# A change to a kernel

A Trainium2 kernel in raw Bass. Each change is traced through the code before it is run; then its result is given, and at the end why.

## The inputs

From the reference program:

~~~python
kernel_name = 'mk_xattn_ffn_d2_seqx_r8_0e7dd9'
~~~

The reference program's inputs, by name, type and shape:

~~~text
x: float32 [4, 256, 256]
ctx_1024: float32 [4, 256, 128]
L0_xattn_in_proj_w: float32 [256, 128]
L0_xattn_conv_w: float32 [256, 1, 4]
L0_xattn_conv_b: float32 [256]
L0_xattn_x_proj_w: float32 [40, 256]
L0_xattn_dt_proj_w: float32 [256, 8]
L0_xattn_dt_proj_b: float32 [256]
L0_xattn_A_log: float32 [256, 16]
L0_xattn_D: float32 [256]
L0_ffn_W_up: float32 [16, 448, 256]
L0_ffn_W_gate: float32 [16, 448, 256]
L0_ffn_W_down: float32 [16, 256, 448]
L0_ffn_gate_inp: float32 [16, 256]
L1_xattn_in_proj_w: float32 [256, 128]
L1_xattn_conv_w: float32 [256, 4]
L1_xattn_conv_b: float32 [256]
L1_xattn_x_proj_w: float32 [40, 256]
L1_xattn_dt_proj_w: float32 [256, 8]
L1_xattn_dt_proj_b: float32 [256]
L1_xattn_A_log: float32 [256, 16]
L1_xattn_D: float32 [256]
L1_ffn_w_gate: float32 [256, 64]
L1_ffn_w_shared_up: float32 [256, 128]
L1_ffn_w_shared_down: float32 [64, 256]
L1_ffn_w_up: float32 [64, 256, 64]
L1_ffn_w_down: float32 [64, 32, 256]
~~~

## The kernel

This version passes the check below. Parts that the changes do not touch are left out, as marked.

~~~python
from contextlib import ExitStack
import concourse.bass as bass
from concourse import mybir
ALU = mybir.AluOpType
ACT = mybir.ActivationFunctionType
F32 = mybir.dt.float32
F32R = mybir.dt.float32r
BF16 = mybir.dt.bfloat16
AX_X = mybir.AxisListType.X
P = 128
BANK = 512
class Stage:
    def __init__(self, sem):
        self.sem, self.n = sem, 0
    def mark(self, ins, by=1):
        ins.then_inc(self.sem, by)
        self.n += by
        return self.n
def build(nc, x, ctxT, in_projT, ssm_par, x_projT, dt_projT, gate0T, up0T, down0T,
          gate1T, sh_upT, sh_down, grp1, ident_in, sel3_in, tri_in, sel64_in, steps_in, out):
    NL = 2
    B, L = 4, 256
    TOK = B * L
    TT = TOK // P
    C = x.shape[1]
    KC = C // P
    DI = in_projT.shape[2]
    ND = DI // P
    NS = 16
    DR = dt_projT.shape[1]
    HALF = TOK // 2
# ... lines 32 to 41 left out
    RING = 2
# ... lines 43 to 48 left out
    with ExitStack() as ctx:
        def sb(name, shape, dt=F32):
            return ctx.enter_context(nc.sbuf_tensor(name, shape, dt))
        def sem(name):
            return ctx.enter_context(nc.semaphore(name))
        ps = ctx.enter_context(nc.psum_tensor("ps", [P, 8, BANK], F32))
        ident = sb("ident", [P, P])
# ... lines 56 to 58 left out
        xs = sb("xs", [P, TT, C])
        ctx_sb = sb("ctx_sb", [P, TOK])
        inp = sb("inp", [P, NL, DI])
        par = sb("par", [P, NL, ND, 8])
        hpar = sb("hpar", [P, NL, ND, 8])
        alog = sb("alog", [P, NL, ND, NS])
        xpr = sb("xpr", [P, NL, ND, P])
        dtp_w = sb("dtp_w", [DR, NL, DI])
# ... lines 67 to 70 left out
        delta = sb("delta", [P, ND, TOK])
        bc3 = sb("bc3", [P, TOK], BF16)
        negA = sb("negA", [P, NL, ND, NS])
        diagD = sb("diagD", [P, ND, P])
        dtlo = sb("dtlo", [DR, TOK])
        t0 = sb("t0", [P, ND, TOK])
        t1 = sb("t1", [P, ND, TOK])
        dA = sb("dA", [P, RING, ND, HALF])
        dBu = sb("dBu", [P, RING, ND, HALF])
        hs = sb("hs", [P, RING, ND, HALF])
        hC = sb("hC", [P, RING, ND, HALF])
        xn_rows = hs[:, :, :, :].rearrange("p r d t -> p (r d t)").rearrange("p (j c) -> p j c", c=C)
        Csb = sb("Csb", [P, RING, HALF])
        Bsb = sb("Bsb", [P, RING, HALF])
        stats = sb("stats", [P, TT, 6])
        mv = sb("mv", [P, TT, 2])
# ... lines 87 to 92 stand in the diff
        r1 = sb("r1", [P, TT, E1])
        r2 = sb("r2", [P, TT, E1])
        rsum = sb("rsum", [P, TT])
        need = sb("need", [P, TT])
        first1 = sb("first1", [P, TT, E1])
        first0 = sb("first0", [P, TT, E0])
# ... lines 99 to 119 left out
        zero = ysb[:, 0, :]
        gb = [t.rearrange("p (j c) -> p j c", c=C) for t in
              (dA[:, :, :, :].rearrange("p r d t -> p (r d t)"), big, hC[:, :, :, :].rearrange("p r d t -> p (r d t)"),
               delta[:, :, :].rearrange("p d t -> p (d t)"))]
        xd = nc.dram_tensor("xd", ((NB + 1 + RING) * P, C), F32, kind="Internal").ap()
        yd = nc.dram_tensor("yd", (NB * P, C), F32, kind="Internal").ap()
        GR = 4
        GN = grp1.shape[2]
        with (nc.sbuf_tensor("ug0", [P, WR, KC, 2 * H0], F32) as ug0, nc.sbuf_tensor("dn0", [HP, WR, HK, C], F32) as dn0,
# ... lines 129 to 139 stand in the diff
        s_y = [sem(f"s_y{i}") for i in range(RING)]
        s_gk = [sem(f"s_gk{k}") for k in range(TOPK0 - 1)]
        s_gj = [sem(f"s_gj{j}") for j in range(TT)]
        s_scat = [sem(f"s_scat{k}") for k in range(TOPK0)]
# ... lines 144 to 146 left out
        pe_s, act_s, dve_s, pool_s = Stage(sem("pe_s")), Stage(sem("act_s")), Stage(sem("dve_s")), Stage(sem("pool_s"))
        b_ready, c_ready = sem("b_ready"), sem("c_ready")
        da_ready, csb_ready = sem("da_ready"), sem("csb_ready")
        dbu_done, scan_done = sem("dbu_done"), sem("scan_done")
# ... lines 151 to 158 left out
        g_g, g_v, g_w, g_th, g_p, g_q, g_h, g_dn, g_hhi, g_hlo, g_whi, g_wlo = (sem(f"g_{n}") for n in
            ("g", "v", "w", "th", "p", "q", "h", "dn", "hhi", "hlo", "whi", "wlo"))
        block = ctx.enter_context(nc.Block())
        x_t = x.rearrange("(j p) c -> p j c", p=P)
# ... lines 163 to 175 stand in the diff
        POOL = places("zero zr0 nr0_0 nr0_1 y1 zr1 nr1_0 nr1_1 xlo1_0 xlo1_1")
        def has(i, c):
            return not isinstance(i, int) or 0 <= BODY * i + c < NB
        def nth(i, c):
# ... lines 180 to 184 left out
        def bodies(eng, body):
            for h in range(2):
                first = h * BODIES // 2
                with eng.Fori(first, first + BODIES // 2) as i:
                    body(i, h, (i - first) * BSTEP)
            with eng.Fori(BODIES, (SLOTS - LEAD) // BODY) as i:
# ... lines 191 to 199 stand in the diff
            sp.dma_start(ident[:, :], ident_in).then_inc(s_in[2], 16)
            sp.dma_start(sel3[:, :], sel3_in).then_inc(s_in[2], 16)
            sp.dma_start(xs[:, :, :], x_t).then_inc(s_in[3], 16)
            sp.dma_start(tri[:, :, :], tri_in).then_inc(s_in[4], 16)
            sp.dma_start(sel64[:, :], sel64_in).then_inc(s_in[4], 16)
            sp.dma_start(gate0[:, :, :], gate0T).then_inc(s_in[4], 16)
            sp.dma_start(gate1[:, :, :], gate1T).then_inc(s_in[4], 16)
            sp.dma_start(shu[:, :, :], sh_upT).then_inc(s_in[4], 16)
            sp.dma_start(shd[:, :], sh_down).then_inc(s_in[4], 16)
            sp.dma_start(steps[:, :], steps_in).then_inc(s_in[5], 16)
            sp.wait_ge(dve_s.sem, DVE["zero"])
            sp.dma_start(xd.rearrange("(b p) c -> p b c", p=P), zero[:, :].unsqueeze(1).to_broadcast([P, NB + 1 + RING, C])).then_inc(s_zero, 16)
            def load_expert(e, q):
                sp.dma_start(ug0[:, q, :, :], up0T[bass.ds(e, 1), :, :, :].rearrange("o p k n -> (o p) k n")).then_inc(s_w[q], 16)
                sp.dma_start(dn0[:, q, :, :], down0T[bass.ds(e, 1), :, :, :].rearrange("o p k n -> (o p) k n")).then_inc(s_w[q], 16)
            for q in range(WR):
                load_expert(q, q)
            sp.dma_start(yd.rearrange("(b p) c -> p b c", p=P), zero[:, :].unsqueeze(1).to_broadcast([P, NB, C])).then_inc(s_zero, 16)
            for q in range(WR):
                sp.wait_ge(s_w[q], 32)
                sp.sem_inc(w_loaded, 1)
            sp.wait_ge(dve_s.sem, DVE["blocks0"])
            for k in range(TOPK0):
                sp.wait_ge(s_scat[k], TT * 16)
                sp.sem_inc(ranks_in, 1)
            def next_expert(i, q):
                e = i * WR + q
                sp.wait_ge(dn_done, sp.value_load(end_i[0:1, bass.ds(e - WR, 1)], min_val=1, max_val=NB + 1))
                load_expert(e, q)
                sp.wait_ge(s_w[q], i * 32 + 32)
                sp.sem_inc(w_loaded, 1)
            with sp.Fori(1, E0 // WR) as i:
# ... lines 232 to 235 left out
            sp.wait_ge(dn_done, NB + 1)
            for q in range(GR):
                sp.dma_start(g1w[:, q, :], grp1[q]).then_inc(s_g1[q], 16)
            with sp.Fori(1, NG // GR) as i:
                for q in range(GR):
                    sp.wait_ge(g_wlo, i * GR + q - GR + 1)
                    sp.dma_start(g1w[:, q, :], grp1[bass.ds(i * GR + q, 1), :, :].rearrange("o p n -> (o p) n")).then_inc(s_g1[q], 16)
            for h in range(2):
                tiles = slice(h * TT // 2, (h + 1) * TT // 2)
                sp.wait_ge(dve_s.sem, DVE[f"out{h}"])
                sp.dma_start(out_t[:, tiles, :], xs[:, tiles, :]).then_inc(s_store, 16)
            sp.wait_ge(s_store, 32)
        @block.tensor
        def _(pe):
# ... lines 250 to 274 stand in the diff
                for d in range(ND):
                    ins = pe.matmul(ps[:, 7, :], xpr[:, 1, d, :], u[:, d, h * HALF:(h + 1) * HALF],
                                    start=(d == 0), stop=(d == ND - 1))
                mark(ins, f"xdbl1_{h}")
            def dtp1(d, h):
                before = ("xdbl1_1", "v1_0_0", "v1_0_1", "v1_1_0")[2 * d + h]
                pe.wait_ge(act_s.sem, AC[before])
                mark(pe.matmul(ps[:, 7, :], dtp_w[:, 1, d * P:(d + 1) * P], xb[0:DR, h * HALF:(h + 1) * HALF],
                               start=True, stop=True), f"dtp1_{d}_{h}")
            def rep(h, n, q, S):
                rhs = bc3[:, h * HALF:(h + 1) * HALF]
                pe.wait_ge(dbu_done, S + 1)
# ... lines 287 to 291 left out
            def ysum(h, q, S):
                pe.wait_ge(hc_done, S + RING + 1)
                for d in range(ND):
                    ins = pe.matmul(ps[:, 2 * h + d, :], ident[:, :], hC[:, q, d, :],
# ... lines 296 to 304 stand in the diff
                                        u[:, d, h * HALF:(h + 1) * HALF], start=True, stop=True)
                    mark(ins, f"y_init{h}")
                for h in range(2):
                    base = h * NS
# ... lines 309 to 317 left out
                mark(pe.matmul(ps[0:1, 4, 0:1], ident[:, 0:1], ident[:, 0:1], start=True, stop=True), "y_all0")
            def transpose_in(k):
                for h in range(2):
                    pe.wait_ge(dve_s.sem, DVE[f"yz{k}_{h}"])
                    for j in range(h * TT // 2, (h + 1) * TT // 2):
                        for d in range(ND):
                            ins = pe.transpose(ps[:, 4 + j // 2, (j % 2) * C + d * P:(j % 2) * C + (d + 1) * P],
                                               t0[:, d, j * P:(j + 1) * P], ident[:, :])
                    mark(ins, f"yT{k}_{h}")
                for h in range(2):
                    pe.wait_ge(dve_s.sem, DVE[f"xn{k}_{h}"])
# ... lines 329 to 334 left out
            def logits(k, gate, E):
                pe.wait_ge(s_in[4], 6 * 16)
                for h in range(2):
                    pe.wait_ge(act_s.sem, AC[f"xnT{k}_{h}"])
# ... lines 339 to 389 left out
            def rep1(i, h, n, item):
                m, is_c = item // 2, item % 2
                pe.wait_ge(bc_sb, i * (2 * BSTEP) + item + 1)
                pe.matmul(ps[:, 7, :], sel3[:, bass.ds(n + m + NS * is_c, 1)].to_broadcast([P, P]),
                          bc3[:, h * HALF:(h + 1) * HALF], start=True, stop=True).then_inc(bc_ps, 1)
# ... lines 395 to 409 left out
            def ffn0():
# ... lines 411 to 415 left out
                pe.wait_ge(dve_s.sem, DVE["blocks0"])
                pe.wait_ge(act_s.sem, AC["xin1"])
                pe.sem_inc(dn_done, 1)
# ... lines 419 to 437 left out
            def shared_down1():
                for h in range(2):
                    pe.wait_ge(dve_s.sem, DVE[f"sh_h{h}"])
                    for t in range(4):
                        j = 4 * h + t
                        ins = pe.matmul(ps[:, j // 2, (j % 2) * C:(j % 2 + 1) * C], hT[0:P // 2, h, t * P:(t + 1) * P],
                                        shd[:, :], start=(j % 2 == 0), stop=True, skip_group_check=True)
                    mark(ins, f"sh_dn{h}")
# ... lines 446 to 465 left out
            def down1(q, h, n):
                pe.wait_ge(g_hlo, n)
                for t in range(4):
                    j = 4 * h + t
                    ins = parts(ps[:, j // 2, (j % 2) * C:(j % 2 + 1) * C], h_hi, h_lo, w_hi, w_lo,
                                [((slice(None), h, slice(t * P, (t + 1) * P)),
                                  (slice(None), q % RING, slice(4 * P, 4 * P + C)))], False)
                ins.then_inc(g_dn, 1)
            def ffn1():
                pe.wait_ge(pool_s.sem, POOL["xlo1_1"])
                pe.wait_ge(dve_s.sem, DVE["wlo1_1"])
# ... lines 477 to 489 left out
            def earlier(k, E):
                pe.wait_ge(dve_s.sem, DVE[f"sel{k}"])
# ... lines 492 to 494 left out
                        ins = pe.matmul(ps[:, 5, j * E:(j + 1) * E], tri[:, 0 if i == j else 1, :], mk[:, i * E:(i + 1) * E],
                                        start=(i == 0), stop=(i == j))
                if k == 0:
                    for i in range(TT):
# ... lines 499 to 544 stand in the diff
                    with act.Fori(0, NS // RING) as j:
                        for q in range(RING):
                            n = j * RING + q
                            S = n + base
                            act.wait_ge(scan_done, S + 1)
# ... lines 550 to 552 left out
                            act.activation(Csb[:, q, :], ps[:, 6 + q, :], ACT.Copy).then_inc(csb_ready, 1)
            def decay(k, h, n, q):
                for d in range(ND):
                    ins = act.activation(
                        dA[:, q, d, :].rearrange("p (b l) -> p b l", b=2)[:, :, 1:L],
# ... lines 558 to 567 stand in the diff
                    mark(act.activation(xnT[:, :, h * HALF:(h + 1) * HALF], ps[:, 2 * h:2 * h + 2, :], ACT.Copy), f"xnT{k}_{h}")
            act.wait_ge(s_in[1], 48)
# ... lines 570 to 576 stand in the diff
            mixer0()
            take_xn(0)
            act.wait_ge(dve_s.sem, DVE["lsub0"])
            mark(act.activation(r0[:, :, :].rearrange("p j e -> p (j e)")[:, 0:TT * E0],
                                r1[:, :, :].rearrange("p j e -> p (j e)")[:, 0:TT * E0], ACT.Exp), "ex0")
            def take_xin1():
                act.wait_ge(pe_s.sem, PE["xin1"])
                mark(act.activation(t0[:, :, :].rearrange("p d (h t) -> p (d h) t", h=2), ps[:, 0:4, :], ACT.Copy), "xin1")
            def tanh_u1(d):
                act.wait_ge(dve_s.sem, DVE[f"conv1_{d}"])
                mark(act.activation(t1[:, d, :], u[:, d, :], ACT.Tanh), f"th_u1_{d}")
            def take_xdbl1(h):
                act.wait_ge(pe_s.sem, PE[f"xdbl1_{h}"])
                mark(act.activation(xb[:, h * HALF:(h + 1) * HALF], ps[:, 7, :], ACT.Copy), f"xdbl1_{h}")
            def take_dtp1(d, h):
                act.wait_ge(pe_s.sem, PE[f"dtp1_{d}_{h}"])
                mark(act.activation(delta[:, d, h * HALF:(h + 1) * HALF], ps[:, 7, :], ACT.Identity,
                                    bias=par[:, 1, d, 5:6]), f"v1_{d}_{h}")
            def exp1(d):
                act.wait_ge(act_s.sem, AC[f"v1_{d}_1"])
                mark(act.activation(t1[:, d, :], delta[:, d, :], ACT.Abs), f"abs1_{d}")
                act.wait_ge(act_s.sem, AC[f"abs1_{d}"])
                mark(act.activation(t0[:, d, :], t1[:, d, :], ACT.Exp, scale=-1.0), f"e1_{d}")
            def ln1():
                act.wait_ge(act_s.sem, AC["e1_1"])
                mark(act.activation(t1[:, :, :], t0[:, :, :], ACT.Ln, bias=1.0), "ln1")
            def y_start1(d):
                act.wait_ge(dve_s.sem, DVE["bc1"])
                act.wait_ge(pe_s.sem, PE["dtp1_1_1"])
# ... lines 606 to 610 left out
            def gate(i, c):
# ... lines 612 to 616 left out
                act.activation(th[:, c % 2, 0:H0], ps[:, 2 + c % 2, 0:H0], ACT.Tanh, scale=0.5).then_inc(th_done, 1)
            def take_xT(i, c):
# ... lines 619 to 623 left out
                act.activation(xdT[:, c % 2, :, :].rearrange("p k t -> p (k t)"), ps[:, 6, 0:C], ACT.Copy).then_inc(xdT_ready, 1)
                load_rows(i, c + RING)
            def take_hT(i, c):
# ... lines 627 to 631 left out
                act.activation(hT[0:HP, c % 2, :], ps[0:HP, 4, :], ACT.Copy).then_inc(hT_ready, 1)
            def take_y(i, c):
# ... lines 634 to 637 left out
                act.activation(ysb[:, c % 2, :], ps[:, 5, 0:C], ACT.Copy).then_inc(y_evac, 1)
                act.wait_ge(y_evac, nth(i, c) + 2)
                act.dma_start(yd[bass.ds(nth(i, c) * P, P), :], ysb[:, c % 2, :]).then_inc(s_y[c % 2], 16)
            def take_bc(i, item):
# ... lines 642 to 648 left out
                act.activation((Csb if is_c else Bsb)[:, m % 2, :], ps[:, 7, :], ACT.Copy).then_inc(bc_sb, 1)
# ... lines 650 to 673 left out
            act.sem_inc(bc_sb, 1)
            act.sem_inc(y_evac, 1)
            for q in range(RING):
                act.sem_inc(s_y[q], 16)
            act.wait_ge(dve_s.sem, DVE["blocks0"])
# ... lines 679 to 690 left out
            act.wait_ge(dve_s.sem, DVE["delta1"])
# ... lines 692 to 697 left out
            act.sem_inc(y_evac, 2)
            def weights_hi(i, q, free=None):
                act.wait_ge(s_g1[q], i * 16 + 16)
                if free is not None:
                    act.wait_ge(g_dn, free)
                act.activation(selr[:, q % RING, :], sel64[:, bass.ds((i * GR + q) * P, P)], ACT.Copy)
                act.activation(w_hi[:, q % RING, :], g1w[:, q, :], ACT.Copy).then_inc(g_whi, 1)
# ... lines 705 to 711 stand in the diff
                act.wait_ge(act_s.sem, AC[f"xnT1_{h}"])
                mark(act.activation(x_hi[:, :, t], xnT[:, :, t], ACT.Copy), f"xhi1_{h}")
            for h in range(2):
                act.wait_ge(pe_s.sem, PE[f"logit1_{h}"])
                mark(act.activation(r0[:, 4 * h:4 * h + 4, :].rearrange("p j e -> p (j e)"), ps[:, 4 + h, 0:4 * E1],
                                    ACT.Exp, scale=-1.0), f"ex1_{h}")
            for h in range(2):
                act.wait_ge(pe_s.sem, PE[f"sh_up{h}"])
                mark(act.activation(th[P // 2:P, h, :], ps[P // 2:P, 6 + h, :], ACT.Tanh, scale=0.5), f"sh_th{h}")
            for h in range(2):
                act.wait_ge(pe_s.sem, PE[f"wT1_{h}"])
                mark(act.activation(w_of[:, h * HALF:(h + 1) * HALF], ps[:, 6 + h, :], ACT.Copy), f"whi1_{h}")
            def half_group(h, n):
                act.wait_ge(g_g, n + 1)
                act.wait_ge(g_p, n + 1)
                act.activation(th[:, h, :], ps[:, 4, :], ACT.Tanh, scale=0.5).then_inc(g_th, 1)
# ... lines 728 to 730 left out
                act.activation(h_hi[:, h, :], hT[:, h, :], ACT.Copy).then_inc(g_hhi, 1)
# ... lines 732 to 747 left out
        def _(pool):
# ... lines 749 to 753 left out
            pool.memset(first1[:, :, :], 1.0).then_inc(pool_s.sem, 1)
            pool.sem_inc(hc_done, RING)
            def rstd_of(stat, tiles=slice(0, TT)):
                pool.wait_ge(dve_s.sem, DVE[stat])
                pool.tensor_tensor(rstd[:, tiles], mv[:, tiles, 1], expo[:, tiles], ALU.pow).then_inc(pool_s.sem, 1)
# ... lines 759 to 762 left out
            with pool.Fori(0, STEPS // RING) as i:
                for q in range(RING):
                    S = i * RING + q
                    pool.wait_ge(scan_done, S + RING + 1)
# ... lines 767 to 771 left out
            pool.wait_ge(dve_s.sem, DVE["slots0"])
# ... lines 773 to 777 left out
            pool.sem_inc(hc1, RING)
            pool.wait_ge(act_s.sem, AC["y1_1"])
# ... lines 780 to 790 left out
            pool.sem_inc(pool_s.sem, 1)
            stored = [pool.value_load(end_g[0:1, e:e + 1], min_val=3, max_val=NB + 3) for e in range(E0 - TOPK0, E0 - 1)]
            for k in range(TOPK0):
                pool.wait_ge(y_evac, stored[k] if k < TOPK0 - 1 else NB + 3)
                pool.sem_inc(rows_stored, 1)
# ... lines 796 to 801 left out
            for h in range(2):
                rstd_of(f"nstat1_{h}", slice(4 * h, 4 * h + 4))
            for h in range(2):
                t = slice(h * HALF, (h + 1) * HALF)
                pool.wait_ge(act_s.sem, AC[f"xhi1_{h}"])
                pool.tensor_tensor(x_lo[:, :, t], xnT[:, :, t], x_hi[:, :, t].bitcast(F32), ALU.subtract).then_inc(pool_s.sem, 1)
            with pool.Fori(0, NG // GR) as i:
                for q in range(GR):
                    pool.wait_ge(g_whi, i * GR + q + 1)
                    pool.tensor_tensor(w_lo[:, q % RING, :], g1w[:, q, :], w_hi[:, q % RING, :].bitcast(F32), ALU.subtract).then_inc(g_wlo, 1)
        @block.vector
        def _(dve):
            dch = Stage(sem("dch"))
            def link(ins):
                dch.mark(ins)
                dve.wait_ge(dch.sem, dch.n)
            def mark(ins, name, wait=False):
                assert DVE[name] == dve_s.n + 1, name
# ... lines 820 to 870 stand in the diff
                    ins = dve.scalar_tensor_tensor(u[:, d, :], t1[:, d, :], 1.0, u[:, d, :], ALU.add, ALU.mult)
                mark(ins, "u1")
            def split_bc1():
                dve.wait_ge(act_s.sem, AC["xdbl1_1"])
                r = y1[:, 1, :]
                link(dve.tensor_copy(bc3[:, :], xb))
                link(dve.tensor_tensor(r[64:P], xb[64:P], bc3[64:P, :], ALU.subtract))
                link(dve.tensor_copy(bc3[64:P, :], r[64:P]))
                mark(dve.tensor_tensor(bc3[96:P, :], r[96:P], bc3[96:P, :], ALU.subtract), "bc1")
            def w1(d):
                dve.wait_ge(act_s.sem, AC[f"e1_{d}"])
                link(dve.tensor_scalar(du[:, d, :], t0[:, d, :], 1.0, None, ALU.add))
                mark(dve.scalar_tensor_tensor(du[:, d, :], du[:, d, :], 1.0, t0[:, d, :], ALU.subtract, ALU.subtract), f"w1_{d}", True)
            def delta1():
                dve.wait_ge(act_s.sem, AC["ln1"])
                link(dve.tensor_tensor(t1[:, :, :], t1[:, :, :], du[:, :, :], ALU.subtract))
# ... lines 887 to 906 stand in the diff
            def scan(q):
                return dve.tensor_tensor_scan(hs[:, q, :, :].rearrange("p a b -> p (a b)"),
                                              dA[:, q, :, :].rearrange("p a b -> p (a b)"),
                                              dBu[:, q, :, :].rearrange("p a b -> p (a b)"), 0.0, ALU.mult, ALU.add)
            def mixer0():
                for h in range(2):
                    base = h * NS
                    with dve.Fori(0, NS // RING) as j:
                        for q in range(RING):
                            S = j * RING + q + base
                            dve.wait_ge(b_ready, S + 1)
                            drive(h, q, ps[:, 4 + q, :]).then_inc(dbu_done, 1)
                            dve.wait_ge(da_ready, S + 1)
                            dve.wait_ge(dbu_done, S + RING + 1)
                            dve.wait_ge(hc_done, S + 1)
                            scan(q).then_inc(scan_done, 1)
            def norm_stats(name, tiles, seen=0):
                for j in tiles[seen:]:
                    ins = dve.bn_stats(stats[:, j, :], xs[:, j, :])
                link(ins)
                for j in tiles:
                    ins = dve.bn_aggr(mv[:, j, :], stats[:, j, :])
# ... lines 929 to 960 stand in the diff
                    t = slice(h * HALF, (h + 1) * HALF)
                    link(dve.tensor_tensor(y1[:, :, t], y1[:, :, t], t0[:, :, t], ALU.mult))
                    dve.wait_ge(act_s.sem, AC[f"zth1_{h}"])
                    mark(dve.scalar_tensor_tensor(t0[:, :, t], t1[:, :, t], 1.0, y1[:, :, t], ALU.add, ALU.mult), f"yz1_{h}")
            def norm_out(k):
                xf = xs[:, :, :].rearrange("p j c -> p (j c)")
                for h in range(2):
                    part = xf[:, h * 2 * BANK:(h + 1) * 2 * BANK]
                    dve.wait_ge(pe_s.sem, PE[f"yT{k}_{h}"])
                    link(dve.tensor_tensor(part, part, ps[:, 4 + 2 * h:6 + 2 * h, :].rearrange("p h t -> p (h t)"), ALU.add))
                    norm_stats(f"nstat{k}_{h}", range(4 * h, 4 * h + 4))
                for h in range(2):
                    dve.wait_ge(pool_s.sem, POOL[f"nr{k}_{h}"])
                    for j in range(4 * h, 4 * h + 4):
                        ins = dve.tensor_scalar(xn_rows[:, j, :], xs[:, j, :], mv[:, j, 0:1],
                                                rstd[:, j:j + 1], ALU.subtract, ALU.mult)
                    mark(ins, f"xn{k}_{h}")
# ... lines 978 to 981 left out
            def pick(score, E, top, tiles=slice(0, TT)):
# ... lines 983 to 991 left out
                at = slice(tiles.start * E, tiles.stop * E)
                link(dve.tensor_tensor_scan(flat(r0, E)[:, at], flat(first0 if E == E0 else first1, E)[:, at],
                                            flat(r1, E)[:, at], 0.0, ALU.mult, ALU.add))
                link(dve.tensor_scalar(need[:, tiles], need[:, tiles], -1.0, float(top), ALU.mult, ALU.add))
# ... lines 996 to 1002 stand in the diff
            dve.wait_ge(pe_s.sem, PE["logit0_1"])
            l0 = by_e(lg, E0)
            link(dve.tensor_copy(flat(lg, E0).rearrange("p (h n) -> p h n", h=2), ps[:, 4:6, 0:TT // 2 * E0]))
            pick(l0, E0, TOPK0)
            mark(dve.tensor_tensor(by_e(r1, E0), l0, top8[:, :, 0:1].to_broadcast([P, TT, E0]), ALU.subtract), "lsub0")
# ... lines 1008 to 1016 left out
            dve.wait_ge(s_in[5], 16)
            link(dve.tensor_tensor_scan(rank, flat(first0, E0), flat(r2, E0), 0.0, ALU.mult, ALU.add))
            link(dve.tensor_tensor(sel, over_k(rank), ks.unsqueeze(2).to_broadcast([P, TOPK0, NE]), ALU.is_equal))
            link(dve.tensor_tensor(sel, sel, over_k(flat(r2, E0)), ALU.mult))
            dve.wait_ge(pe_s.sem, PE["pos0"])
# ... lines 1022 to 1025 left out
            link(dve.tensor_tensor_scan(endb[:, :], first1[:, 0, 1:1 + E0], nblk[:, :], 0.0, ALU.mult, ALU.add))
            link(dve.tensor_tensor(startb[:, :], endb[:, :], nblk[:, :], ALU.subtract))
# ... lines 1028 to 1054 left out
            dve.wait_ge(act_s.sem, AC["ex0"])
# ... lines 1056 to 1061 left out
            for s in (dbu1, scan1):
                dve.sem_inc(s, RING)
# ... lines 1064 to 1111 left out
            for h in range(2):
                tiles = slice(4 * h, 4 * h + 4)
                dve.wait_ge(act_s.sem, AC[f"ex1_{h}"])
# ... lines 1115 to 1122 left out
            for h in range(2):
                dve.wait_ge(act_s.sem, AC[f"sh_th{h}"])
                link(dve.scalar_tensor_tensor(pg[P // 2:P, h, :], th[P // 2:P, h, :], 1.0, ps[P // 2:P, 6 + h, :], ALU.add, ALU.mult))
                mark(dve.scalar_tensor_tensor(hT[0:P // 2, h, :], pg[P // 2:P, h, :], 0.5, ps[0:P // 2, 6 + h, :], ALU.mult, ALU.mult), f"sh_h{h}")
            dve.wait_ge(pe_s.sem, PE["pos1"])
# ... lines 1128 to 1131 left out
            for h in range(2):
                t = slice(h * HALF, (h + 1) * HALF)
                dve.wait_ge(act_s.sem, AC[f"whi1_{h}"])
                mark(dve.tensor_tensor(w_of[E1:P, t], ps[E1:P, 6 + h, :], w_of[E1:P, t].bitcast(F32), ALU.subtract), f"wlo1_{h}")
            for s in (g_p, g_q, g_h):
                dve.sem_inc(s, 1)
            with dve.Fori(0, NG) as i:
                for h in range(2):
# ... lines 1140 to 1149 left out
                    dve.tensor_tensor(h_lo[:, h, :], hT[:, h, :], h_hi[:, h, :].bitcast(F32), ALU.subtract).then_inc(g_hlo, 1)
# ... lines 1151 to 1155 left out
def lay_out(inp):
# ... lines 1157 to 1159 left out
    P = 128
    x = g["x"]
    B, L, C = x.shape
    ctxt = g["ctx_1024"].reshape(B * L, -1).T
    par = np.zeros((P, 2, 2, 24), f)
    xpr = np.zeros((P, 2, 2, P), f)
# ... lines 1166 to 1184 left out
    E, H, _ = up.shape
# ... lines 1186 to 1191 left out
    E1, _, H2 = wu.shape
# ... lines 1193 to 1232 left out
~~~

## The check

Each version is built for the chip and then run in the instruction-level simulator with its race detector on. The run must end, and the outputs must be finite and agree with the reference within bounds. A version can fail by a data race, a semaphore race, a deadlock, NaN or inf, wrong values, a read of memory that it has not written, or a refusal by the build. The simulator fills memory that was never written with NaN and refuses most reads of bytes that still belong to an earlier tile.

## Change 1, to the kernel above

~~~diff
--- before.py
+++ after.py
@@ -87,6 +87,7 @@
         rstd = sb("rstd", [P, TT])
         expo = sb("expo", [P, TT])
         xnT = sb("xnT", [P, KC, TOK])
+        gate_th = xnT
         lg = sb("lg", [P, TT, E1])
         top8 = sb("top8", [P, TT, 8])
         r0 = sb("r0", [P, TT, E1])
@@ -129,11 +130,13 @@
               nc.sbuf_tensor("u", [P, ND, TOK], F32) as u, nc.sbuf_tensor("du", [P, ND, TOK], F32) as du,
               nc.sbuf_tensor("y1", [P, ND, TOK], F32) as y1):
             xb = y1[:, 0, :]
+            z0 = y1
         g1w = sb("g1w", [P, GR, GN])
         w_hi, w_lo = sb("w_hi", [P, RING, GN], F32R), sb("w_lo", [P, RING, GN], F32R)
         x_hi, x_lo = sb("x_hi", [P, KC, TOK], F32R), sb("x_lo", [P, KC, TOK], F32R)
         selr, w_of = sb("selr", [P, RING, P], F32R), sb("w_of", [P, TOK], F32R)
         h_hi, h_lo = sb("h_hi", [P, RING, BANK], F32R), sb("h_lo", [P, RING, BANK], F32R)
+        s_par, s_ctx = sem("s_par"), sem("s_ctx")
         s_in = [sem(f"s_in{i}") for i in range(6)]
         s_w = [sem(f"s_w{i}") for i in range(WR)]
         s_xd = [sem(f"s_xd{i}") for i in range(RING)]
@@ -163,13 +166,14 @@
         out_t = out.rearrange("(j p) c -> p j c", p=P)
         def places(*names):
             return {n: i + 1 for i, n in enumerate(" ".join(names).split())}
-        PE = places("xin0 xdbl0 dtp0 y_init0 y_init1 y_all0 yT0_0 yT0_1 xnT0_0 xnT0_1 logit0_0 logit0_1 pos0 xin1",
+        PE = places("xin0_0 xin0_1 xdbl0_0 xdbl0_1 dtp0_0 dtp0_1 y_init0 y_init1 y_all0 yT0_0 yT0_1 xnT0_0 xnT0_1 logit0_0 logit0_1 pos0 xin1",
                     "xdbl1_0 xdbl1_1 dtp1_0_0 dtp1_0_1 dtp1_1_0 dtp1_1_1",
-                    "yT1_0 yT1_1 xnT1_0 xnT1_1 logit1_0 logit1_1 sh_up0 sh_up1 pos1 sh_dn0 sh_dn1 wT1_0 wT1_1")
-        AC = places("negA th_u0 dtlo0 abs0 e0 ln0 zth0 xnT0_0 xnT0_1 ex0 xin1 th_u1_0 th_u1_1 xdbl1_0 xdbl1_1",
+                    "yT1_0 yT1_1 xnT1_0 xnT1_1 logit1_0 logit1_1 sh_up0 sh_up1 pos1 wT1_0 wT1_1 sh_dn0 sh_dn1")
+        AC = places("negA tap0_0 tap0_1 th_u0_0 th_u0_1 bc0_0 bc0_1 v0_0 abs0_0 e0_0 v0_1 abs0_1 e0_1 ln0_0 ln0_1 zth0 xnT0_0 xnT0_1 ex0 xin1 th_u1_0 th_u1_1 xdbl1_0 xdbl1_1",
                     "v1_0_0 v1_0_1 v1_1_0 abs1_0 e1_0 v1_1_1 abs1_1 e1_1 y1_0 ln1 y1_1",
                     "zth1_0 zth1_1 xnT1_0 xnT1_1 xhi1_0 xhi1_1 ex1_0 ex1_1 sh_th0 sh_th1 whi1_0 whi1_1")
-        DVE = places("zero hpar conv0 u0 bc0 v0 w0 delta0 du0 consts zstat0 zh0 G0 yz0_0 yz0_1 nstat0_0 nstat0_1 xn0_0 xn0_1",
+        DVE = places("zero hpar conv0_0 conv0_1 consts u0_0 u0_1 zstat0 bc0_0 bc0_1 w0_0 w0_1 zh0",
+                     "delta0_0 du0_0 delta0_1 du0_1 G0 yz0_0 yz0_1 nstat0_0 nstat0_1 xn0_0 xn0_1",
                      "lsub0 sel0 slots0 blocks0 route0 conv1_0 conv1_1 u1 bc1 w1_0 w1_1 delta1 du1",
                      "zstat1 zh1_0 zh1_1 yz1_0 yz1_1 nstat1_0 nstat1_1 xn1_0 xn1_1 sel1 sh_h0 sh_h1 route1",
                     "wlo1_0 wlo1_1 out0 out1")
@@ -191,9 +195,10 @@
                 body(i, None, None)
         @block.sync
         def _(sp):
-            sp.dma_start(ctx_sb[:, :], ctxT).then_inc(s_in[0], 16)
+            sp.dma_start(ctx_sb[:, 0:HALF], ctxT[:, 0:HALF]).then_inc(s_in[0], 16)
             sp.dma_start(inp[:, :, :], in_projT.rearrange("k p d -> p k d")).then_inc(s_in[0], 16)
-            sp.dma_start(par[:, :, :, :], ssm_par[:, :, :, 0:8]).then_inc(s_in[0], 16)
+            sp.dma_start(par[:, :, :, :], ssm_par[:, :, :, 0:8]).then_inc(s_par, 16)
+            sp.dma_start(ctx_sb[:, HALF:TOK], ctxT[:, HALF:TOK]).then_inc(s_ctx, 16)
             sp.dma_start(alog[:, :, :, :], ssm_par[:, :, :, 8:8 + NS]).then_inc(s_in[1], 16)
             sp.dma_start(xpr[:, :, :, :], x_projT).then_inc(s_in[1], 16)
             sp.dma_start(dtp_w[:, :, :], dt_projT.rearrange("k r d -> r k d")).then_inc(s_in[1], 16)
@@ -250,25 +255,29 @@
             def mark(ins, name):
                 assert PE[name] == pe_s.n + 1, name
                 pe_s.mark(ins)
-            def project_in(k):
+            def project_in(k, h):
                 for d in range(ND):
-                    for h in range(2):
-                        ins = pe.matmul(ps[:, 2 * d + h, :], inp[:, k, d * P:(d + 1) * P],
-                                        ctx_sb[:, h * HALF:(h + 1) * HALF], start=True, stop=True)
-                mark(ins, f"xin{k}")
-            def prep0(k=0):
-                pe.wait_ge(dve_s.sem, DVE[f"u{k}"])
-                for h in range(2):
+                    ins = pe.matmul(ps[:, 2 * d + h, :], inp[:, k, d * P:(d + 1) * P],
+                                    ctx_sb[:, h * HALF:(h + 1) * HALF], start=True, stop=True)
+                return ins
+            def prep0():
+                pe.wait_ge(s_in[0], 32)
+                mark(project_in(0, 0), "xin0_0")
+                pe.wait_ge(s_ctx, 16)
+                mark(project_in(0, 1), "xin0_1")
+                pe.wait_ge(s_in[1], 48)
+                for h in range(2):
+                    pe.wait_ge(dve_s.sem, DVE[f"u0_{h}"])
                     for d in range(ND):
-                        ins = pe.matmul(ps[:, 4 + h, :], xpr[:, k, d, :], u[:, d, h * HALF:(h + 1) * HALF],
+                        ins = pe.matmul(ps[:, 4 + h, :], xpr[:, 0, d, :], u[:, d, h * HALF:(h + 1) * HALF],
                                         start=(d == 0), stop=(d == ND - 1))
-                mark(ins, f"xdbl{k}")
-                pe.wait_ge(act_s.sem, AC[f"dtlo{k}"])
-                for d in range(ND):
-                    for h in range(2):
-                        ins = pe.matmul(ps[:, 2 * d + h, :], dtp_w[:, k, d * P:(d + 1) * P],
+                    mark(ins, f"xdbl0_{h}")
+                for h in range(2):
+                    pe.wait_ge(act_s.sem, AC[f"bc0_{h}"])
+                    for d in range(ND):
+                        ins = pe.matmul(ps[:, 2 * d + h, :], dtp_w[:, 0, d * P:(d + 1) * P],
                                         dtlo[:, h * HALF:(h + 1) * HALF], start=True, stop=True)
-                mark(ins, f"dtp{k}")
+                    mark(ins, f"dtp0_{h}")
             def xdbl1(h):
                 pe.wait_ge(act_s.sem, AC["xdbl1_0"] if h else AC["th_u1_1"])
                 pe.wait_ge(dve_s.sem, DVE["u1"])
@@ -296,9 +305,10 @@
                                     start=False, stop=True, skip_group_check=True)
                 ins.then_inc(y_done, 1)
             def mixer0():
-                pe.wait_ge(dve_s.sem, DVE["consts"])
+                pe.wait_ge(dve_s.sem, DVE["bc0_1"])
                 for q in range(RING):
                     rep(0, q, q, q)
+                pe.wait_ge(act_s.sem, AC["v0_1"])
                 for h in range(2):
                     for d in range(ND):
                         ins = pe.matmul(ps[:, 2 * h + d, :], diagD[:, d, :],
@@ -499,46 +509,60 @@
                         ins = pe.matmul(ps[:, 5, TT * E:(TT + 1) * E], tri[:, 1, :], mk[:, i * E:(i + 1) * E],
                                         start=(i == 0), stop=(i == TT - 1))
                 mark(ins, f"pos{k}")
-            pe.wait_ge(s_in[0], 48)
-            project_in(0)
-            pe.wait_ge(s_in[1], 48)
             prep0()
             pe.sem_inc(y_done, RING)
             mixer0()
             transpose_in(0)
             logits(0, gate0, E0)
             earlier(0, E0)
-            project_in(1)
+            project_in(1, 0)
+            mark(project_in(1, 1), "xin1")
             ffn0()
             transpose_in(1)
             logits(1, gate1, E1)
             shared_up1()
             earlier(1, E1)
-            shared_down1()
             pe.wait_ge(dve_s.sem, DVE["route1"])
             for h in range(2):
                 for j in range(4):
                     ins = pe.transpose(ps[:, 6 + h, j * P:(j + 1) * P],
                                        w2x[:, 4 * h + j, :, :].rearrange("p a e -> p (a e)"), ident[:, :])
                 mark(ins, f"wT1_{h}")
+            shared_down1()
             ffn1()
         @block.scalar
         def _(act):
             def mark(ins, name):
                 assert AC[name] == act_s.n + 1, name
                 act_s.mark(ins)
-            def prep0(k=0):
-                act.wait_ge(dve_s.sem, DVE[f"conv{k}"])
-                mark(act.activation(t0[:, :, :], u[:, :, :], ACT.Tanh), f"th_u{k}")
-                act.wait_ge(pe_s.sem, PE[f"xdbl{k}"])
-                mark(act.activation(dtlo[:, :].rearrange("p (h t) -> p h t", h=2), ps[0:DR, 4:6, :], ACT.Copy), f"dtlo{k}")
-                act.wait_ge(dve_s.sem, DVE[f"v{k}"])
-                mark(act.activation(t1[:, :, :], delta[:, :, :], ACT.Abs), f"abs{k}")
-                act.wait_ge(act_s.sem, AC[f"abs{k}"])
-                mark(act.activation(t0[:, :, :], t1[:, :, :], ACT.Exp, scale=-1.0), f"e{k}")
-                act.wait_ge(act_s.sem, AC[f"e{k}"])
-                act.wait_ge(dve_s.sem, DVE[f"w{k}"])
-                mark(act.activation(t1[:, :, :], t0[:, :, :], ACT.Ln, bias=1.0), f"ln{k}")
+            def prep0():
+                halves = [slice(h * HALF, (h + 1) * HALF) for h in range(2)]
+                act.wait_ge(dve_s.sem, DVE["hpar"])
+                for h, t in enumerate(halves):
+                    act.wait_ge(pe_s.sem, PE[f"xin0_{h}"])
+                    for d in range(ND):
+                        ins = act.activation(u[:, d, t], ps[:, 2 * d + h, :], ACT.Identity, scale=hpar[:, 0, d, 3:4],
+                                             bias=hpar[:, 0, d, 4:5])
+                    mark(ins, f"tap0_{h}")
+                for h, t in enumerate(halves):
+                    act.wait_ge(dve_s.sem, DVE[f"conv0_{h}"])
+                    mark(act.activation(t0[:, :, t], u[:, :, t], ACT.Tanh), f"th_u0_{h}")
+                for h, t in enumerate(halves):
+                    act.wait_ge(pe_s.sem, PE[f"xdbl0_{h}"])
+                    act.activation(dtlo[:, t], ps[0:DR, 4 + h, :], ACT.Copy)
+                    mark(act.activation(bc3[:, t], ps[:, 4 + h, :], ACT.Copy), f"bc0_{h}")
+                for h, t in enumerate(halves):
+                    act.wait_ge(pe_s.sem, PE[f"dtp0_{h}"])
+                    for d in range(ND):
+                        ins = act.activation(delta[:, d, t], ps[:, 2 * d + h, :], ACT.Identity, bias=par[:, 0, d, 5:6])
+                    mark(ins, f"v0_{h}")
+                    act.wait_ge(act_s.sem, AC[f"v0_{h}"])
+                    mark(act.activation(t1[:, :, t], delta[:, :, t], ACT.Abs), f"abs0_{h}")
+                    act.wait_ge(act_s.sem, AC[f"abs0_{h}"])
+                    mark(act.activation(t0[:, :, t], t1[:, :, t], ACT.Exp, scale=-1.0), f"e0_{h}")
+                for h, t in enumerate(halves):
+                    act.wait_ge(act_s.sem, AC[f"e0_{h}"])
+                    mark(act.activation(t1[:, :, t], t0[:, :, t], ACT.Ln, bias=1.0), f"ln0_{h}")
             def mixer0():
                 for h in range(2):
                     base = h * NS
@@ -558,10 +582,6 @@
                         delta[:, d, h * HALF:(h + 1) * HALF].rearrange("p (b l) -> p b l", b=2)[:, :, 1:L],
                         ACT.Exp, scale=negA[:, k, d, bass.ds(n, 1)])
                 return ins
-            def gate_in(k, h, tag):
-                t = slice(0, TOK) if h is None else slice(h * HALF, (h + 1) * HALF)
-                act.wait_ge(dve_s.sem, DVE[f"zh{tag}"])
-                mark(act.activation(t1[:, :, t], t0[:, :, t], ACT.Tanh), f"zth{tag}")
             def take_xn(k):
                 for h in range(2):
                     act.wait_ge(pe_s.sem, PE[f"xnT{k}_{h}"])
@@ -570,7 +590,9 @@
             ins = act.activation(negA[:, :, :, :], alog[:, :, :, :], ACT.Exp)
             mark(ins, "negA")
             prep0()
-            gate_in(0, None, "0")
+            act.wait_ge(dve_s.sem, DVE["zh0"])
+            mark(act.activation(gate_th[:, :, :], z0[:, :, :], ACT.Tanh), "zth0")
+            act.wait_ge(dve_s.sem, DVE["du0_1"])
             act.sem_inc(csb_ready, RING)
             act.wait_ge(dve_s.sem, DVE["consts"])
             act.wait_ge(pool_s.sem, POOL["zero"])
@@ -705,7 +727,9 @@
             weights_hi(0, 0)
             weights_hi(0, 1)
             for h in range(2):
-                gate_in(1, h, f"1_{h}")
+                t = slice(h * HALF, (h + 1) * HALF)
+                act.wait_ge(dve_s.sem, DVE[f"zh1_{h}"])
+                mark(act.activation(t1[:, :, t], t0[:, :, t], ACT.Tanh), f"zth1_{h}")
             take_xn(1)
             for h in range(2):
                 t = slice(h * HALF, (h + 1) * HALF)
@@ -820,51 +844,53 @@
                 dve_s.mark(ins)
                 if wait:
                     dve.wait_ge(dve_s.sem, dve_s.n)
-            def conv(k, d, src):
-                dst = u[:, d, :].rearrange("p (b l) -> p b l", b=B)
-                link(dve.tensor_scalar(dst, src, hpar[:, k, d, 3:4], hpar[:, k, d, 4:5], ALU.mult, ALU.add))
+            def taps(k, d, dst, src):
                 for s in range(1, 4):
                     ins = dve.scalar_tensor_tensor(dst[:, :, s:L], src[:, :, 0:L - s], hpar[:, k, d, 3 - s:4 - s],
                                                    dst[:, :, s:L], ALU.mult, ALU.add)
                     if s < 3:
                         link(ins)
                 return ins
-            def prep0(k=0):
-                dve.wait_ge(pe_s.sem, PE[f"xin{k}"])
-                for d in range(ND):
-                    ins = conv(k, d, ps[:, 2 * d:2 * d + 2, :].rearrange("p h (b l) -> p (h b) l", b=2))
-                mark(ins, f"conv{k}")
-                dve.wait_ge(act_s.sem, AC[f"th_u{k}"])
-                mark(dve.scalar_tensor_tensor(u[:, :, :].rearrange("p a b -> p (a b)"), t0[:, :, :].rearrange("p a b -> p (a b)"), 1.0,
-                                              u[:, :, :].rearrange("p a b -> p (a b)"), ALU.add, ALU.mult), f"u{k}", True)
-                dve.wait_ge(pe_s.sem, PE[f"xdbl{k}"])
-                x2 = ps[:, 4:6, :]
-                p3 = bc3[:, :].rearrange("p (h t) -> p h t", h=2)
-                r = t0[:, 0, :].rearrange("p (h t) -> p h t", h=2)
-                dve.wait_ge(act_s.sem, AC[f"dtlo{k}"])
-                link(dve.tensor_copy(p3, x2))
-                link(dve.tensor_tensor(r[64:P], x2[64:P], p3[64:P], ALU.subtract))
-                link(dve.tensor_copy(p3[64:P], r[64:P]))
-                mark(dve.tensor_tensor(p3[96:P], r[96:P], p3[96:P], ALU.subtract), f"bc{k}")
-                dve.wait_ge(pe_s.sem, PE[f"dtp{k}"])
-                for d in range(ND):
-                    ins = dve.tensor_scalar(delta[:, d, :], ps[:, 2 * d:2 * d + 2, :].rearrange("p h t -> p (h t)"),
-                                            par[:, k, d, 5:6], None, ALU.add)
-                mark(ins, f"v{k}")
-                dve.wait_ge(act_s.sem, AC[f"e{k}"])
-                e2 = t0[:, :, :].rearrange("p a b -> p (a b)")
-                w2 = du[:, :, :].rearrange("p a b -> p (a b)")
-                d2 = delta[:, :, :].rearrange("p a b -> p (a b)")
-                l2 = t1[:, :, :].rearrange("p a b -> p (a b)")
-                link(dve.tensor_scalar(w2, e2, 1.0, None, ALU.add))
-                mark(dve.scalar_tensor_tensor(w2, w2, 1.0, e2, ALU.subtract, ALU.subtract), f"w{k}", True)
-                dve.wait_ge(act_s.sem, AC[f"ln{k}"])
-                link(dve.tensor_tensor(l2, l2, w2, ALU.subtract))
-                mark(dve.scalar_tensor_tensor(d2, d2, 0.0, l2, ALU.max, ALU.add), f"delta{k}", True)
-                mark(dve.tensor_tensor(w2, d2, u[:, :, :].rearrange("p a b -> p (a b)"), ALU.mult), f"du{k}")
+            halves = [slice(h * HALF, (h + 1) * HALF) for h in range(2)]
+            def prep0():
+                for h, t in enumerate(halves):
+                    dve.wait_ge(act_s.sem, AC[f"tap0_{h}"])
+                    for d in range(ND):
+                        ins = taps(0, d, u[:, d, t].rearrange("p (b l) -> p b l", b=2),
+                                   ps[:, 2 * d + h, :].rearrange("p (b l) -> p b l", b=2))
+                    mark(ins, f"conv0_{h}")
+                constants()
+                for h, t in enumerate(halves):
+                    dve.wait_ge(act_s.sem, AC[f"th_u0_{h}"])
+                    mark(dve.scalar_tensor_tensor(u[:, :, t], t0[:, :, t], 1.0, u[:, :, t], ALU.add, ALU.mult), f"u0_{h}")
+                dve.wait_ge(s_in[3], 16)
+                norm_stats("zstat0", range(TT))
+                for h, t in enumerate(halves):
+                    dve.wait_ge(act_s.sem, AC[f"bc0_{h}"])
+                    link(dve.tensor_tensor(du[64:P, 0, t], ps[64:P, 4 + h, :], bc3[64:P, t], ALU.subtract))
+                    link(dve.tensor_copy(bc3[64:P, t], du[64:P, 0, t]))
+                    mark(dve.tensor_tensor(bc3[96:P, t], du[96:P, 0, t], bc3[96:P, t], ALU.subtract), f"bc0_{h}")
+                for h, t in enumerate(halves):
+                    dve.wait_ge(act_s.sem, AC[f"e0_{h}"])
+                    link(dve.tensor_scalar(du[:, :, t], t0[:, :, t], 1.0, None, ALU.add))
+                    mark(dve.scalar_tensor_tensor(du[:, :, t], du[:, :, t], 1.0, t0[:, :, t], ALU.subtract, ALU.subtract), f"w0_{h}")
+                dve.wait_ge(pool_s.sem, POOL["zr0"])
+                link(dve.tensor_scalar(rstd[:, :], rstd[:, :], 0.5, None, ALU.mult))
+                for j in range(TT):
+                    ins = half_norm(z0, j)
+                mark(ins, "zh0")
+                for h, t in enumerate(halves):
+                    dve.wait_ge(act_s.sem, AC[f"ln0_{h}"])
+                    link(dve.tensor_tensor(t1[:, :, t], t1[:, :, t], du[:, :, t], ALU.subtract))
+                    mark(dve.scalar_tensor_tensor(delta[:, :, t], delta[:, :, t], 0.0, t1[:, :, t], ALU.max, ALU.add), f"delta0_{h}", True)
+                    mark(dve.tensor_tensor(du[:, :, t], delta[:, :, t], u[:, :, t], ALU.mult), f"du0_{h}")
+                dve.wait_ge(act_s.sem, AC["zth0"])
+                mark(dve.scalar_tensor_tensor(gate_th[:, :, :], gate_th[:, :, :], 1.0, z0[:, :, :], ALU.add, ALU.mult), "G0", True)
             def conv1(d):
                 dve.wait_ge(act_s.sem, AC["xin1"])
-                mark(conv(1, d, t0[:, d, :].rearrange("p (b l) -> p b l", b=B)), f"conv1_{d}")
+                dst, src = (a[:, d, :].rearrange("p (b l) -> p b l", b=B) for a in (u, t0))
+                link(dve.tensor_scalar(dst, src, hpar[:, 1, d, 3:4], hpar[:, 1, d, 4:5], ALU.mult, ALU.add))
+                mark(taps(1, d, dst, src), f"conv1_{d}")
             def u1():
                 for d in range(ND):
                     dve.wait_ge(act_s.sem, AC[f"th_u1_{d}"])
@@ -887,20 +913,15 @@
                 mark(dve.scalar_tensor_tensor(delta[:, :, :], delta[:, :, :], 0.0, t1[:, :, :], ALU.max, ALU.add), "delta1", True)
             def du1():
                 mark(dve.tensor_tensor(du[:, :, :], delta[:, :, :], u[:, :, :], ALU.mult), "du1", True)
-            mark(dve.memset(zero[:, :], 0.0), "zero")
-            dve.wait_ge(s_in[0], 48)
-            mark(dve.tensor_scalar(hpar[:, :, :, :], par[:, :, :, :], 0.5, None, ALU.mult), "hpar", True)
-            prep0()
-            dve.wait_ge(s_in[2], 32)
-            for d in range(ND):
-                dve.tensor_scalar(diagD[:, d, :], ident[:, :], par[:, 0, d, 6:7], None, ALU.mult)
-            dve.wait_ge(act_s.sem, AC["negA"])
-            dve.wait_ge(pool_s.sem, POOL["zero"])
-            dve.memset(first0[:, :, 0:1], 0.0)
-            dve.memset(first1[:, :, 0:1], 0.0)
-            mark(dve.tensor_scalar(negA[:, :, :, :], negA[:, :, :, :], -1.0, None, ALU.mult), "consts", True)
-            dve.sem_inc(dbu_done, RING)
-            dve.sem_inc(scan_done, RING)
+            def constants():
+                dve.wait_ge(s_in[2], 32)
+                for d in range(ND):
+                    dve.tensor_scalar(diagD[:, d, :], ident[:, :], par[:, 0, d, 6:7], None, ALU.mult)
+                dve.wait_ge(act_s.sem, AC["negA"])
+                dve.wait_ge(pool_s.sem, POOL["zero"])
+                dve.memset(first0[:, :, 0:1], 0.0)
+                dve.memset(first1[:, :, 0:1], 0.0)
+                mark(dve.tensor_scalar(negA[:, :, :, :], negA[:, :, :, :], -1.0, None, ALU.mult), "consts")
             def drive(h, q, row):
                 return dve.tensor_tensor(dBu[:, q, :, :], du[:, :, h * HALF:(h + 1) * HALF],
                                          row.unsqueeze(1).to_broadcast([P, ND, HALF]), ALU.mult)
@@ -929,32 +950,20 @@
                 link(ins)
                 v = mv[:, tiles[0]:tiles[-1] + 1, 1]
                 mark(dve.tensor_scalar(v, v, EPS, None, ALU.add), name)
-            def half_norm(j):
-                return dve.tensor_scalar(t0[:, j % 2, (j // 2) * L:(j // 2 + 1) * L], xs[:, j, :], mv[:, j, 0:1],
+            def half_norm(z, j):
+                return dve.tensor_scalar(z[:, j % 2, (j // 2) * L:(j // 2 + 1) * L], xs[:, j, :], mv[:, j, 0:1],
                                          rstd[:, j:j + 1], ALU.subtract, ALU.mult)
-            def gate_in0():
-                dve.wait_ge(s_in[3], 16)
-                norm_stats("zstat0", range(TT))
-                dve.wait_ge(pool_s.sem, POOL["zr0"])
-                link(dve.tensor_scalar(rstd[:, :], rstd[:, :], 0.5, None, ALU.mult))
-                for j in range(TT):
-                    ins = half_norm(j)
-                mark(ins, "zh0", True)
-                dve.wait_ge(act_s.sem, AC["zth0"])
-                z = t0[:, :, :].rearrange("p a b -> p (a b)")
-                g = t1[:, :, :].rearrange("p a b -> p (a b)")
-                mark(dve.scalar_tensor_tensor(g, g, 1.0, z, ALU.add, ALU.mult), "G0", True)
             def times_gate0():
                 dve.wait_ge(pe_s.sem, PE["y_all0"])
                 for h in range(2):
                     t = slice(h * HALF, (h + 1) * HALF)
-                    mark(dve.tensor_tensor(t0[:, :, t], ps[:, 2 * h:2 * h + 2, :], t1[:, :, t], ALU.mult), f"yz0_{h}")
+                    mark(dve.tensor_tensor(t0[:, :, t], ps[:, 2 * h:2 * h + 2, :], gate_th[:, :, t], ALU.mult), f"yz0_{h}")
             def times_gate1():
                 dve.wait_ge(pool_s.sem, POOL["zr1"])
                 link(dve.tensor_scalar(rstd[:, :], rstd[:, :], 0.5, None, ALU.mult))
                 for h in range(2):
                     for j in range(4 * h, 4 * h + 4):
-                        ins = half_norm(j)
+                        ins = half_norm(t0, j)
                     mark(ins, f"zh1_{h}", True)
                 dve.wait_ge(pool_s.sem, POOL["y1"])
                 for h in range(2):
@@ -996,7 +1005,12 @@
                 link(dve.tensor_tensor(cum, cum, need[:, tiles].unsqueeze(2).to_broadcast([P, n, E]), ALU.is_le))
                 link(dve.tensor_tensor(eq, eq, cum, ALU.mult))
                 link(dve.tensor_tensor(gt, gt, eq, ALU.add))
-            gate_in0()
+            mark(dve.memset(zero[:, :], 0.0), "zero")
+            dve.wait_ge(s_par, 16)
+            mark(dve.tensor_scalar(hpar[:, :, :, :], par[:, :, :, :], 0.5, None, ALU.mult), "hpar", True)
+            prep0()
+            dve.sem_inc(dbu_done, RING)
+            dve.sem_inc(scan_done, RING)
             mixer0()
             times_gate0()
             norm_out(0)
~~~

### Trace

1. Hunks in order.
 - `gate_th = xnT` and `z0 = y1`: names over existing buffers. `s_par`, `s_ctx`: two semaphores.
 - PE, AC and DVE tables: layer-0 prep is split by half, and `wT1_*` now precedes `sh_dn*`.
 - SP: ctx load cut in two; `s_in[0]` totals 32, `s_par` 16, `s_ctx` 16.
 - PE: `project_in(k, h)`, `prep0` by halves (banks 0-5), mixer entry waits on `bc0_1` and `v0_1`, `shared_down1` moved.
 - ACT: the first tap, bc3 copy and delta bias move here; tanh of the gate goes into xnT; new wait on `du0_1`.
 - DVE: taps and softplus by halves; constants and norm now inside `prep0`; residual in du; gate in z0/gate_th; sem_incs of `dbu_done`/`scan_done` moved later.

2. Counter positions. DVE marks run zero, hpar, conv0_0, conv0_1, consts(5), u0_0, u0_1, zstat0(8), bc0_0, bc0_1(10), w0_0, w0_1, zh0(13), delta0_0, du0_0, delta0_1, du0_1(17), G0(18). That is the table. ACT marks: negA, tap ×2, th_u ×2, bc ×2 (7), v0_0, abs0_0, e0_0, v0_1, abs0_1, e0_1 (13), ln ×2 (15), zth0(16). It matches. PE: xin0 ×2, xdbl0 ×2, dtp0 ×2, y_init ×2; it matches, and `xin1` is marked once, on the second half. The asserts hold.

3. Loads. `pe.wait_ge(s_in[0], 32)` is the full sum of ctx half 0 and inp, so no partial count is used. `s_ctx` 16 precedes the second half. hpar waits `s_par` 16. ACT reads `par[:, 0, d, 5:6]` with no DMA wait of its own: is it ordered? ACT waited for `hpar`, whose DVE instruction followed `s_par`. Closed. Any reader of `s_in[0]` in omitted lines cannot be seen.

4. Input projection and conv. h=0 writes banks 0 and 2, h=1 banks 1 and 3, each 512 fp32, one bank. ACT reads 0 and 2 after `xin0_0` while PE writes 1 and 3. DVE taps read 0 and 2 after `tap0_0` while ACT reads 1 and 3. No bank is shared at one time. ACT Identity gives `scale*in+bias` with hpar columns 3 and 4, the old tensor_scalar. A half is 2 batches of 256, so the shifted taps stay within a batch. Inside `taps`, steps 1 and 2 are linked; step 3 is followed only by other bytes. ACT reads u after `conv0_h`, and DVE updates u after `th_u0_h`, which contains that order. One PSUM input per tap instruction: legal.

5. `constants()` reads par, ident (s_in[2] 32), negA and first1 after their waits. `consts` lost its wait: who needs it? ACT waits `consts`; PE waits `bc0_1`=10, above 5, and diagD was issued before that. The Trainium skill calls the VectorE queue strict FIFO, and the first later `link` or waited mark passes only after these complete. sel3 and ident reach PE through the same chain.

6. xdbl and bc3. PE h=0 waits `u0_0`, writes bank 4; h=1 writes bank 5 after `u0_1`. ACT copies bank 4+h into dtlo and bc3, marking the second. DVE then does `du[64:P,0,t] = ps - bc3`, link, bf16 copy, link, subtract on 96:P. The values equal the old ones; SBUF operands begin at equal partitions. DVE on bank 4 can overlap ACT on bank 5 or PE on bank 5 only. dtp0_0 overwrites banks 0 and 2: are the taps done? PE had passed `u0_1`=7, after both convs, and ACT taps precede them. Closed.

7. Softplus. ACT writes delta half h from banks h and 2+h while PE writes the others. e0_0 overwrites t0 half 0, last read by u0_0, which PE passed before dtp0_0. Abs→Exp→Ln each wait on their input. ln0 dropped the wait on w0: does it clobber w's input? It writes t1 and only reads t0; w0 writes du. No conflict.
 du: w0_0 overwrites residual half 0, whose final reader precedes the links of bc0_1. w0_1 overwrites half 1 after the link in w0_0. The Trainium skill warns that a same-engine read-after-write needs a semaphore. The subtract `t1 - du` reads w0_1, which had no wait; the rstd `link` lies between, and its completion follows w0_1's. u was covered by the same links. `delta0_h` waits before du0_h reads it.

8. Gate. z0 is written after `zr0`; pool computes that from `zstat0`. xs has `s_in[3]` 16. y1 lives in the same `with` as u, du and ug0, so none of those overlaps it, and its layer-1 writes follow. ACT writes xnT after zh0, G0 updates it after zth0, and the yz0 products read it. ACT's real xnT write waits PE `xnT0_h`, itself behind DVE `xn0_h`, later than yz0_h. Is xnT read before it is written? Its first writer is zth0, and the first reader is G0. Both tiles are [P,2,1024], KC being 2 by the two-bank copy. Aliases in the omitted declarations are not visible.

9. Mixer entry. ACT decay reads delta: the new `act.wait_ge(dve_s.sem, DVE["du0_1"])` covers it. Does that wait loop? du0_1 needs ln0_1, already issued by ACT; zh0 needs only pool and e0_1. G0 needs zth0, issued before the wait. DVE then adds RING to `dbu_done` and `scan_done`; PE `rep` at S=0 needs 1, S=1 needs 2: met. Pool waits for scan_done ≥ 3 at S=0, the first scan. DVE's S=0 drive needs b_ready 1, which PE gives. rep writes banks 4+q after `bc0_1`, which follows ACT and DVE reads. y_init writes banks 0-3 after `v0_1`, the last ACT reader. du is complete through G0's wait. No cycle.

10. Moved `shared_down1`. Transposes overwrite banks 6 and 7, last read by sh_h0/sh_h1; the old guard was shared_down1's wait. `DVE["route1"]` comes after sh_h1 in the table, and sh_h waits for sh_th on ACT. Guarded. Now whi1 may run before sh_dn: could DVE's first group overwrite hT[0:64] while sh_dn reads it? The hT product lies in omitted lines, but its input is the group's up matmul, issued in `ffn1()` after sh_dn, and matmuls complete in program order. Banks 0-3 still receive sh_dn, with the same start flags, before `down1` accumulates.

11. Weighing. No fault is met in the printed lines. The riskiest new access is the gate kept in xnT across the whole mixer; the chain yz0_h → xn0_h → PE xnT0_h → ACT copy closes it. Next is the unwaited w0_1, closed by the rstd link. Residual doubt is omitted users of old counts or aliases. The forecast is a pass.

Verdict before the run: it passes the check (chance of passing: 90 in 100).

### Result

The version passed the check.

## Why change 1 passed

A near version failed with a data race:

~~~text
RaceCondition: Single-core race (core 0)
WRITE(t1) without proper synchronization with prior op READ(t1) which is DVE instruction #40, but this WRITE is only synchronized with DVE instructions through #21.
Prior Instruction I-5236 : DVE TensorCopy wait:S[dch]>=11 out=[dt.bfloat16@bc3_set+65536:[[1024, 64], [1, 512]]] in=[dt.float32@t1_set+131072:[[2048, 64], [1, 512]]]  update:S[dch]++1
Current Instruction I-3426 : ACT Activation wait:S[act_s]>=8 out=[dt.float32@t1_set:[[2048, 128], [1024, 2], [1, 512]]] in=[dt.float32@delta_set:[[2048, 128], [1024, 2], [1, 512]], 0, 1, 0] func=ActivationFunctionType.Abs  update:S[act_s]++1
~~~

From that version to this one:

~~~diff
--- before.py
+++ after.py
@@ -868,7 +868,7 @@
                 for h, t in enumerate(halves):
                     dve.wait_ge(act_s.sem, AC[f"bc0_{h}"])
-                    link(dve.tensor_tensor(t1[64:P, 0, t], ps[64:P, 4 + h, :], bc3[64:P, t], ALU.subtract))
-                    link(dve.tensor_copy(bc3[64:P, t], t1[64:P, 0, t]))
-                    mark(dve.tensor_tensor(bc3[96:P, t], t1[96:P, 0, t], bc3[96:P, t], ALU.subtract), f"bc0_{h}")
+                    link(dve.tensor_tensor(du[64:P, 0, t], ps[64:P, 4 + h, :], bc3[64:P, t], ALU.subtract))
+                    link(dve.tensor_copy(bc3[64:P, t], du[64:P, 0, t]))
+                    mark(dve.tensor_tensor(bc3[96:P, t], du[96:P, 0, t], bc3[96:P, t], ALU.subtract), f"bc0_{h}")
                 for h, t in enumerate(halves):
                     dve.wait_ge(act_s.sem, AC[f"e0_{h}"])
~~~

The easiest place to break is the scratch for the B/C residual. Before the change, ACT's Abs waited for `DVE[f"v{k}"]`, which stood behind the whole bc split. Now ACT writes delta itself, and PE's `dtp0_{h}` waits only for ACT's `bc0_{h}`. So ACT can reach `mark(act.activation(t1[:, :, t], delta[:, :, t], ACT.Abs), f"abs0_{h}")` and then the Exp into t0 while DVE is still splitting the residual.

This version keeps the residual in du: `link(dve.tensor_copy(bc3[64:P, t], du[64:P, 0, t]))`. In the printed prep only DVE touches du. Its next writer, w0_h, comes after a later `link` that outlasts the last residual read.

The near version used t1. Its message pairs DVE's TensorCopy reading t1 from +131072 (64 × 2048, half 0) with ACT's Abs writing t1 half 0 at `act_s>=8`. Eight is v0_0, a mark of ACT itself. ACT was ordered only through DVE instruction #21, and the copy is #40. By the code, t0 would likely race in the same way with `e0_{h}` (not run).

The deciding rule comes from the message and the code: a write on one engine needs a wait chain from the earlier read on another.

The trace in hindsight. The forecast was right. Steps 6 and 7 decided it: they follow the residual in du and find ordered overwrites of du and t0. They do not say that ACT's Abs and Exp are no longer ordered after DVE's split, which is why du is needed, so the central risk is closed only in part.

Step 5 is false in "reads par, ident (s_in[2] 32), negA and first1": `dve.memset(first1[:, :, 0:1], 0.0)` writes first1.

Step 6 is false in the word "only" of "DVE on bank 4 can overlap ACT on bank 5 or PE on bank 5 only": PE's `dtp0_0` waits for ACT's `bc0_0` and not for DVE's, so PE and then ACT can also be on banks 0 and 2 while DVE reads bank 4. The banks differ, but this is the same run-ahead that lets ACT reach Abs.

Step 9 rests on left-out lines for b_ready, and step 10 for the first hT write. The pass settles these for the simulator, along with the unwaited `w0_1` and the gate held in xnT. It settles nothing about the chip.

To carry over. When work moves to another engine and a wait is dropped with it, list what that wait also ordered, and check each scratch buffer still in use against the next writer on the engine that now runs ahead.
